# A change to a kernel

A Trainium2 kernel in raw Bass for eight cores. Each change is traced through the code before it is run; then its result is given, and at the end why.

## The inputs

From the reference program:

~~~python
kernel_name = 'mk_recurrent_d2_jaxref_1024_f71ae9'
~~~

The reference program's inputs, by name, type and shape, before any split over the cores:

~~~text
L0_attn_x: float32 [8, 2048, 1024]
L0_attn_Wz: float32 [1024, 1024]
L0_attn_bz: float32 [1024]
L0_attn_Wh: float32 [1024, 1024]
L0_attn_bh: float32 [1024]
L0_ffn_w_gate: int32 [3072, 1024]
L0_ffn_w_up: int32 [3072, 1024]
L0_ffn_w_down: int32 [1024, 3072]
L1_attn_W_qkv: float32 [3072, 1024]
L1_ffn_W_r: float32 [1024, 1024]
L1_ffn_W_k: float32 [1024, 1024]
L1_ffn_W_v: float32 [1024, 1024]
L1_ffn_mu_r: float32 [1024]
L1_ffn_mu_k: float32 [1024]
~~~

## The kernel

This version passes the check below. Parts that the changes do not touch are left out, as marked.

~~~python
import collections
import contextlib
import numpy as np
import ml_dtypes
import concourse.bass as bass
import concourse.mybir as mybir
from concourse.bass_utils import run_bass_kernel_spmd
F32 = mybir.dt.float32
BF16 = mybir.dt.bfloat16
F16 = mybir.dt.float16
I32 = mybir.dt.int32
AF = mybir.ActivationFunctionType
# ... lines 13 to 16 left out
NC8, NM, NT = 8, 24, 16
# ... lines 18 to 24 left out
XRK = X1 + 16384
TMP = XRK + 16384
WR = TMP + 8192
ZZ = WR + 8192
ST = ZZ + 10240
SQ = ST + 2048
SB = SQ + 2048
COLS = SB + 4608
KACT, WQ, WK = HB, HB + 8192, HB + 16384
PT, PB = (HB, HB + 8192, TMP), HB + 16384
XRH, XKH = (XRK, X1), (XRK + 8192, X1 + 8192)
WD = ZZ
HS = ZZ + 6144
GG = HS + 2048
MD, ACCX, ACCQ = SB, HS, ST
RS, TS, GO, AQK = GG, HS, ZZ, ZZ
VV, YY = X1, XRK
XC, GC = WR, WR + 4096
OUTC = [ZZ + 8192, ZZ + 9216, ST, ST + 1024]
TT, WX = XRK + 8192, XRK + 4096
SBUFS = [SB, SB + 1536, SB + 3072, TMP + 2048]
SBUFS1, P5S, P5S1 = SBUFS[:3] + [ZZ + 2048], [GG, GG + 1024], [ZZ + 4096, ZZ + 5120]
# ... lines 47 to 60 stand in the diff
        self.sem, self.table, self.known, self.step, self.n = sem, table, known, step, 0
    def did(self, *key):
        self.n += self.step
        self.table[key] = self.n
        return self.step
    def at(self, *key):
        return self.table[key] if self.known else self.table.get(key, 1)
# ... lines 68 to 71 left out
def emit(tables, known):
    nc = bass.Bass("TRN2", target_bir_lowering=False, dynamic_dma_scratch_size=8192)
    te, ve, se, po, sy = nc.tensor, nc.vector, nc.scalar, nc.gpsimd, nc.sync
    def din(name, shape, dt):
        return nc.dram_tensor(name, shape, dt, kind="ExternalInput").ap()
# ... lines 77 to 96 left out
    S = es.enter_context(nc.sbuf_tensor("S", [128, COLS], BF16))
    ones = es.enter_context(nc.sbuf_tensor("ones", [128, 128], BF16))
    ident = es.enter_context(nc.sbuf_tensor("ident", [128, 128], F16))
    CB = es.enter_context(nc.sbuf_tensor("CB", [128, 64], F32))
    BN = es.enter_context(nc.sbuf_tensor("BN", [128, 16 * 12], F32))
    MV = es.enter_context(nc.sbuf_tensor("MV", [128, 64], F32))
# ... lines 103 to 106 left out
    def hf16(col, n):
        return S[:, col:col + n].bitcast(F16)
    def fp(col, n):
        return S[:, col:col + 2 * n].bitcast(F32)
    def ps(b, n=512):
        return PS[:, b * 512:b * 512 + n]
# ... lines 113 to 116 left out
    def count(name, step=1):
# ... lines 118 to 120 left out
    tr, gate, up, down, zed, hid = [count("pe_" + n) for n in ("tr", "gate", "up", "down", "zed", "hid")]
    sums, kay, ar, vee, fold = [count("pe_" + n) for n in ("sums", "kay", "ar", "vee", "fold")]
    yproj, score, attn = [count("pe_" + n) for n in ("yproj", "score", "attn")]
    prod = count("pe_prod")
    eps_set, bn, aggr, vnorm, vcopy, htile = [count("v_" + n) for n in ("eps", "bn", "aggr", "norm", "copy", "htile")]
    nbz, zhalf, bterm, aterm, scan, carry = [count("v_" + n) for n in ("nbz", "zhalf", "bterm", "aterm", "scan", "carry")]
    sg, xone, allx, allq, hi, lo = [count("v_" + n) for n in ("sg", "xone", "allx", "allq", "hi", "lo")]
    mub, musq, var, cent, xnone = [count("v_" + n) for n in ("mub", "musq", "var", "cent", "xnone")]
    edf, emul, edge, mixr, mixk = [count("v_" + n) for n in ("edf", "emul", "edge", "mixr", "mixk")]
    gprod, ycopy, vvcopy, smax, nmax, omul, oadd = [
        count("v_" + n) for n in ("gprod", "ycopy", "vvcopy", "smax", "nmax", "omul", "oadd")]
    tee, wsum, mid, c22, kact1 = [count("v_" + n) for n in ("tee", "wsum", "mid", "c22", "kact")]
    amean, astat, anorm, acopy, sil = [count("a_" + n) for n in ("mean", "stat", "norm", "copy", "sil")]
    gsil, tanh, square, lnv, rstd1 = [count("a_" + n) for n in ("gsil", "tanh", "square", "lnv", "rstd1")]
    relu, kact, rtanh, gout, fcopy = [count("a_" + n) for n in ("relu", "kact", "rtanh", "gout", "fcopy")]
# ... lines 136 to 138 left out
    accx, accq, pcent, mdf = [count("p_" + n) for n in ("accx", "accq", "cent", "mdf")]
# ... lines 140 to 143 left out
    place = tables.setdefault("banks", {})
    before = {}
    wseq, ends, step = [], [], 0
    for h in range(2):
        for m in range(4):
            wseq += [("g", h, m), ("u", h, m)]
            ends += [step + PLAIN[h].index((m, 1))] * 2
        step += 8
        for i, (kind, _, p) in enumerate(UNITS[h]):
# ... lines 153 to 162 stand in the diff
    for o in range(NC8):
        wseq += [("v", 0, o), ("r", 0, o)]
        ends += [step + o, step + o]
    step += NC8
    wseq += [("k", 1, o) for o in range(4)]
    ends += [step + o for o in range(4)]
    step += 4
    for i, (kind, _, p) in enumerate(UNITS1):
        wseq += [(kind, 1, 2 * p), (kind, 1, 2 * p + 1)]
        ends += [step + i, step + i + 1]
    wpos = {key: k for k, key in enumerate(wseq)}
# ... lines 174 to 176 left out
    for k, (kind, _, _) in enumerate(wseq):
        q = min(range(12 if kind in "gu" else 8), key=lambda q: (holder[q], q))
        slots.append(q)
        held.append(holder[q])
        holder[q] = k
# ... lines 182 to 188 stand in the diff
        kind, h, i = wseq[k]
        if kind in "gu" and i < 4:
            return up.sem, up.at(h, i, 1)
        if (kind, h, i // 2) in ORDER:
            return prod.sem, prod.at(4 if i % 2 else 2, kind, h, i // 2)
        if kind in "zh":
            return hid.sem, hid.at(h, i, 1)
        return (kay.sem, kay.at(h, i)) if kind == "k" else (vee.sem, vee.at(h, i))
# ... lines 197 to 205 stand in the diff
        kind, h, p = u
        if kind == "V":
            return xn_sum(h, (3, 2, 1, 4)[n - 1], c)[:, p * 128:(p + 1) * 128]
        if n == 3 and kind != "y":
# ... lines 210 to 212 left out
        kind, h, p = u
# ... lines 214 to 218 left out
    def t_part(u, n, c):
        kind, h, _ = u
        if kind == "y":
            return xn_sum(0, n, c)
        if kind == "V":
            return bf(WVS + (n - 1) * 2048 + c * 512, 512)
# ... lines 225 to 231 stand in the diff
        kind, h, p = u
        if kind == "y":
            return [(2 * p + a, s) for a in range(2) for s in range(2)]
        if kind == "V":
            return [(8 * h + p + 4 * a, s) for a in range(2) for s in range(2)]
        return [(h, 2 * p + a, s) for a in range(2) for s in range(2)]
    def place_of(u, n):
        return place[(u, (0, 2, 3, 1)[n])]
# ... lines 240 to 254 stand in the diff
    def xb_tile(i):
        return hf16(XRK + (i % 4) * 1024, 1024)
    def normed(i):
        return (anorm.sem, anorm.at(i)) if i in ACT_NORMS else (vnorm.sem, vnorm.at(i))
    def xb_read(i):
        return (tr.sem, tr.at(i)) if i < 8 else (l_xn[i % 4].sem, l_xn[i % 4].at(i))
# ... lines 261 to 263 left out
        return (acopy.sem, acopy.at(i)) if i in ACT_COPIES else (vcopy.sem, vcopy.at(i))
    def xn_span(h, c, s):
        return hf16(XN + h * 8192 + c * 1024 + s * 512, 512)
    def xn_half(h):
        return chunks(hf16(XN + h * 8192, 8192), 8)
    def xn_tile(tt, c):
        return hf16(XN + (tt // 8) * 8192 + c * 1024 + (tt % 8) * 128, 128)
    def h_span(m, s):
# ... lines 272 to 277 stand in the diff
        return bf(HS + n * 512, 512)
    stats1 = [(fp(ST, 512), fp(ST + 1024, 512)), (fp(SQ, 512), fp(SQ + 1024, 512))]
    def on_pool(h, n):
        return h == 0 or n % 2 == 1
    def centring(h, n):
        s, q = n // 4, n % 4
        x = chunks(fp(X1 + q * 4096, 2048), 2)[:, :, s * 512:(s + 1) * 512]
        mu = stats1[s][0].rearrange("p (c j) -> p c j", c=1)
        return x, bass.broadcast_tensor_aps(x, mu)[1], chunks(fp(TMP + 4096 * (n % 2), 1024), 2)
# ... lines 287 to 294 left out
    def tensor():
        free = collections.deque((b, (l_id.sem, 16)) for b in range(8))
        def take(key, bank=None):
            b, old = next(x for x in free if bank in (None, x[0]))
# ... lines 299 to 312 left out
        def transpose(i):
            te.wait_ge(*normed(i))
            b, old = take(("tr", i))
# ... lines 316 to 324 left out
        def gate_up(h, m, s, other=None):
            k = wpos["g", h, m]
            te.wait_ge(*w_here(k))
            b, old = take(("g", h, m, s))
# ... lines 329 to 334 left out
            b, old = take(("u", h, m, s))
# ... lines 336 to 338 left out
        def unit_1(u):
            if u[0] == "y":
                te.wait_ge(fcopy.sem, fcopy.at(u[2] // 2, 7))
            elif u[0] == "V":
                te.wait_ge(l_wvt.sem, l_wvt.at(7))
            else:
                te.wait_ge(*w_here(wpos[u[0], u[1], 2 * u[2]]))
            _, old = take((u, 0))
            te.wait_ge(*old)
            if u == ("v", 1, 0):
                te.wait_ge(kact.sem, kact.at(1, 3))
            product((u, 0), True, [(a_tile(u, 0, c), b_span(u, c, 0)) for c in range(4)]).then_inc(prod.sem, prod.did(1, *u))
            take((u, 1))
            _, old = take((u, 2))
            te.wait_ge(*old)
            if u[0] == "V":
                te.wait_ge(tee.sem, tee.at("n", u[1], 3))
            else:
                te.wait_ge(wsum.sem, wsum.at(4, *u))
            te.wait_ge(*tee_here(u, 1))
            product((u, 2), True, [(s_slice(u, 1, c), t_part(u, 1, c)) for c in range(4)]).then_inc(
                prod.sem, prod.did(5, *u))
        def unit_2(u):
            te.wait_ge(seed1.sem, seed1.at(*u))
            if u == ("v", 1, 0):
                te.wait_ge(kact1.sem, kact1.at(1, 6, 1))
                te.wait_ge(kact.sem, kact.at(1, 7, 1))
            product((u, 0), False, [(a_tile(u, 0, 4 + c), b_span(u, 4 + c, 0)) for c in range(4)]).then_inc(
                prod.sem, prod.did(2, *u))
            give((u, 0), *block_read(u, 0))
            te.wait_ge(*tee_here(u, 2))
            product((u, 1), False, [(s_slice(u, 2, c), t_part(u, 2, c)) for c in range(4)]).then_inc(
                prod.sem, prod.did(6, *u))
        def unit_3(u):
            te.wait_ge(mid.sem, mid.at(*u))
            if u[0] != "V":
                te.wait_ge(wsum.sem, wsum.at(3, *u))
            te.wait_ge(*tee_here(u, 3))
            product((u, 1), False, [(s_slice(u, 3, c), t_part(u, 3, c)) for c in range(4)]).then_inc(
                prod.sem, prod.did(7, *u))
            take((u, 3))
            product((u, 2), False, [(s_slice(u, 4, c), b_span(u, 4 + c, 1)) for c in range(4)]).then_inc(prod.sem, prod.did(3, *u))
            give((u, 2), *block_read(u, 1))
        def unit_4(u):
            te.wait_ge(seed3.sem, seed3.at(*u))
            te.wait_ge(*tee_here(u, 4))
            product((u, 3), False, [(a_tile(u, 1, 4 + c), t_part(u, 4, c)) for c in range(4)]).then_inc(
                prod.sem, prod.did(4, *u))
            give((u, 1), *block_read(u, 3))
# ... lines 388 to 394 stand in the diff
            if m0 == 0:
                te.wait_ge(l_d[kd % 2].sem, l_d[kd % 2].at(kd))
                b, old = take(("d", h, e, s))
                te.wait_ge(*old)
            for m in range(m0, m1):
                if e == 0 and m == NM - 2:
                    te.wait_ge(htile.sem, htile.at(h, NM - 1, 1 - s))
                    te.wait_ge(htile.sem, htile.at(h, NM - 1, s))
                ins = te.matmul(ps(place["d", h, e, s]), bf(WD + (kd % 2) * 3072 + m * 128, 128), h_span(m, s),
                                start=(m == 0), stop=(m == NM - 1), skip_group_check=True)
            if m1 == NM:
                ins.then_inc(down.sem, down.did(h, e, s))
                give(("d", h, e, s), gsil.sem, gsil.at(h, e, s))
        def zed_hid(h, e):
            k = wpos["z", h, e]
            te.wait_ge(*w_here(k))
            te.wait_ge(*w_here(k + 1))
            for s in range(2):
                b, old = take(("z", h, e, s))
                give(("z", h, e, s), tanh.sem, tanh.at(h, e, s))
                te.wait_ge(*old)
                mms(b, [(w_tile(k, c), xn_span(h, c, s)) for c in range(NC8)]).then_inc(zed.sem, zed.did(h, e, s))
                b, old = take(("h", h, e, s))
                give(("h", h, e, s), bterm.sem, bterm.at(h, e, s))
                te.wait_ge(*old)
                mms(b, [(w_tile(k + 1, c), xn_span(h, c, s)) for c in range(NC8)]).then_inc(hid.sem, hid.did(h, e, s))
        def norm_sums(h, i):
            te.wait_ge(lo.sem, lo.at(h, i))
            for s in range(2):
                b, old = take(("sum", h, i, s))
# ... lines 425 to 428 left out
        def both_spans(key, k, col, done, *reader):
# ... lines 430 to 432 left out
            for s in range(2):
                b, old = take((*key, s), first + s)
# ... lines 435 to 439 left out
        def y_unit(e, q):
            te.wait_ge(fcopy.sem, fcopy.at(e // 4, 7))
            b, old = take(("Y", e, q))
# ... lines 443 to 464 left out
        def av_unit(q, dc, lo=0, hi=512):
# ... lines 466 to 469 left out
            b, old = take(("o", q, dc, lo))
# ... lines 471 to 483 left out
        for h in range(2):
# ... lines 485 to 493 left out
            us = UNITS[h]
            for i, u in enumerate(us):
                unit_1(u)
                if i:
                    unit_3(us[i - 1])
                unit_2(u)
                if i:
                    unit_4(us[i - 1])
            down_part(h, 0, 0, 0, 5)
            unit_3(us[-1])
            down_part(h, 0, 0, 5, 8)
# ... lines 505 to 512 stand in the diff
        te.wait_ge(mixk.sem, mixk.at(0, 7))
        for o in range(NC8):
            k = wpos["k", 0, o]
            te.wait_ge(*w_here(k))
            both_spans(("k", 0, o), k, XKH[0], kay, relu.sem, relu.at(0, o))
            if o in (2, 3):
                norm_sums(1, o - 2)
        for o in range(NC8):
# ... lines 521 to 523 left out
            both_spans(("r", 0, o), k + 1, XRH[0], ar, rtanh.sem, rtanh.at(0, o))
            te.wait_ge(kact.sem, kact.at(0, 7))
            both_spans(("v", 0, o), k, KACT, vee, gprod.sem, gprod.at(0, o))
        te.wait_ge(mixk.sem, mixk.at(1, 7))
        for o in range(4):
            k = wpos["k", 1, o]
            te.wait_ge(*w_here(k))
            both_spans(("k", 1, o), k, XKH[1], kay, relu.sem, relu.at(1, o))
# ... lines 532 to 541 left out
        for hf in range(2):
            for c in range(NC8):
                b, old = take(("f", hf, c))
# ... lines 545 to 575 left out
    def vector():
# ... lines 577 to 589 left out
        def copy(i):
            dst = xn_half(i // 8)[:, :, (i % 8) * 128:(i % 8 + 1) * 128]
# ... lines 592 to 597 left out
        def block_out(u, n):
            kind, h, _ = u
# ... lines 600 to 605 left out
            elif kind == "k" and n < 2:
                ve.wait_ge(relu.sem, relu.at(h, o, s))
                ve.tensor_mul(bf(KACT + o * 1024 + s * 512, 512), r_block(n), r_block(n)).then_inc(
                    kact1.sem, kact1.did(h, o, s))
            elif kind == "y" and n < 2:
                ve.wait_ge(*block_formed(u, n))
                ve.tensor_copy(bf(YY + blocks(u)[n][0] * 2048 + s * 512, 512), c).then_inc(
                    ycopy.sem, ycopy.did(*blocks(u)[n]))
            elif kind == "V" and n < 2:
                ve.wait_ge(*block_formed(u, n))
                ve.tensor_copy(bf(VV + blocks(u)[n][0] * 1024 + s * 512, 512), c).then_inc(
                    vvcopy.sem, vvcopy.did(*blocks(u)[n]))
            elif kind == "v":
                ve.wait_ge(rtanh.sem, rtanh.at(h, o, s))
                ve.wait_ge(*block_formed(u, n))
                ve.scalar_tensor_tensor(r_block(n), r_block(n), 1.0, c, ALU.add, ALU.mult).then_inc(
                    gprod.sem, gprod.did(h, o, s))
        def subtract(x, t, n, *key):
# ... lines 624 to 626 left out
            ve.tensor_sub(t[n - 1], a, b).then_inc(tee.sem, tee.did(*key))
        def x_tees(h, n):
            x = xn_half(h)
            t = [chunks(hf16(TT + i * 2048, 2048), 4) for i in range(4)]
            if n == 1:
# ... lines 632 to 638 stand in the diff
        def mix_tees(kind, n):
            x = chunks(bf({"k": XKH, "r": XRH}[kind][1], 8192), 8)
            t = [chunks(bf(TOF[kind] + i * 2048, 2048), 4) for i in range(4)]
            if n == 1:
                done = kay if kind == "k" else ar
                ve.wait_ge(done.sem, done.at(0, 7))
                ve.wait_ge(mixk.sem, mixk.at(1, 7))
            if n in (2, 4):
                ve.wait_ge(tee.sem, tee.at(kind, n // 2))
            subtract(x, t, n, kind, n)
        def kact_tees(n, c, m):
# ... lines 650 to 658 left out
            if n in (2, 4):
                ve.wait_ge(tee.sem, tee.at("v", 1, 0) if n == 2 else tee.at("v", 2, c // 2))
            a, b = {1: (lo[:, :, 512:1024], lo[:, :, 0:512]), 2: (hi[:, :, 512:1024], t[0]),
                    3: (hi[:, :, 512:1024], lo[:, :, 512:1024]), 4: (hi[:, :, 0:512], t[1])}[n]
            ve.tensor_sub(t[n - 1], a, b).then_inc(tee.sem, tee.did("v", n, c // 2))
# ... lines 664 to 672 left out
        def wv_tees(n):
# ... lines 674 to 679 left out
            if n in (2, 4):
                ve.wait_ge(tee.sem, tee.at("w", n // 2))
            a, b, op = {1: (lo[:, :, 0:512], lo[:, :, 512:1024], ALU.subtract), 2: (hi[:, :, 512:1024], t[0], ALU.subtract),
                        3: (hi[:, :, 512:1024], lo[:, :, 512:1024], ALU.add), 4: (hi[:, :, 0:512], t[1], ALU.subtract)}[n]
            ve.tensor_tensor(t[n - 1], a, b, op).then_inc(tee.sem, tee.did("w", n))
        def y_sums(u):
# ... lines 686 to 690 left out
            if p == 0:
                ve.wait_ge(prod.sem, prod.at(4, *UNITS1[-1]))
# ... lines 693 to 698 left out
        def s_sums(u):
            if u[0] == "V":
                return
            if u[0] == "y":
                y_sums(u)
                return
            kind, h, p = u
# ... lines 706 to 713 stand in the diff
            ve.tensor_sub(s_part(u, 2), s_part(u, 1), a[:, 0:512]).then_inc(wsum.sem, wsum.did(2, *u))
            ve.tensor_sub(b[:, 0:512], a[:, 0:512], b[:, 0:512]).then_inc(wsum.sem, wsum.did(3, *u))
            ve.wait_ge(wsum.sem, wsum.at(2, *u))
            ve.tensor_sub(s_part(u, 4), a[:, 512:1024], s_part(u, 2)).then_inc(wsum.sem, wsum.did(4, *u))
        def add_p5(u, last):
            if last:
                ve.wait_ge(seed3.sem, seed3.at(*u))
                ve.tensor_add(ps(place[(u, 1)]), p5_copy(u), ps(place[(u, 1)])).then_inc(c22.sem, c22.did(*u))
            else:
                ve.wait_ge(p5copy.sem, p5copy.at(*u))
                ve.wait_ge(prod.sem, prod.at(6, *u))
                ve.tensor_add(ps(place[(u, 2)]), p5_copy(u), ps(place[(u, 1)])).then_inc(mid.sem, mid.did(*u))
        def unit_period(us, i):
            if i:
                add_p5(us[i - 1], True)
                block_out(us[i - 1], 1)
                block_out(us[i - 1], 3)
            if i < len(us):
                block_out(us[i], 0)
                add_p5(us[i], False)
            if i:
                block_out(us[i - 1], 2)
            if i + 2 < len(us):
                s_sums(us[i + 2])
# ... lines 738 to 746 stand in the diff
            ve.tensor_add(fp(ACCQ, 1024), fp(ACCQ, 1024), fp(SQ, 1024)).then_inc(allq.sem, allq.did(h))
            ve.wait_ge(allq.sem, allq.at(h))
            high_low(h, 1, fp(ACCQ, 1024))
        def high_low(h, i, a):
# ... lines 751 to 768 stand in the diff
            init = 0.0 if h == 0 else CB[:, CAR + e:CAR + e + 1]
            ve.tensor_tensor_scan(zv, av, zv, init, ALU.mult, ALU.add).then_inc(scan.sem, scan.did(h, e))
            ve.wait_ge(scan.sem, scan.at(h, e))
            if h == 0:
                ve.tensor_copy(CB[:, CAR + e:CAR + e + 1], zv[:, 1023:1024]).then_inc(carry.sem, carry.did(e))
                ve.wait_ge(carry.sem, carry.at(e))
            ve.wait_ge(gsil.sem, gsil.at(h, e, 1))
            ve.tensor_mul(zv, zv, g).then_inc(sg.sem, sg.did(h, e))
            ve.wait_ge(sg.sem, sg.at(h, e))
            ve.wait_ge(l_xt[e].sem, l_xt[e].at(h, e))
            ve.tensor_add(x1_chunk(e), zv, x1_chunk(e)).then_inc(xone.sem, xone.did(h, e))
        def norm_mean(h):
            ve.wait_ge(lo.sem, lo.at(h, 1))
            for s in range(2):
                mu, rs = stats1[s]
                ve.wait_ge(sums.sem, sums.at(h, 0, s))
                ve.tensor_scalar(mu, ps(place["sum", h, 0, s]), 1.0 / D, None, ALU.mult).then_inc(mub.sem, mub.did(h, s))
# ... lines 786 to 794 left out
        def affine(h, n):
# ... lines 796 to 801 left out
            done = pcent if on_pool(h, n) else cent
# ... lines 803 to 809 left out
        def first_column(h):
            xf = xn_half(h)[:, :, 0:1]
            dst = [chunks(bf(o, 8192), 8)[:, :, 0:1] for o in (XRH[h], XKH[h])]
# ... lines 813 to 868 left out
        for h in range(2):
            for n, (m, s) in enumerate(PLAIN[h]):
# ... lines 871 to 873 left out
                if h == 0:
# ... lines 875 to 888 left out
                    elif n == 7:
                        x_tees(0, 3)
                        ve.wait_ge(l_cb.sem, 16)
                        ve.tensor_scalar(CB[:, NBZ:NBZ + 8], CB[:, 0:8], 0.5, None, ALU.mult).then_inc(nbz.sem, nbz.did())
# ... lines 893 to 901 left out
                elif n == 5:
                    s_sums(UNITS[1][1])
            for i in range(len(UNITS[h]) + 1):
                unit_period(UNITS[h], i)
                if h == 0 and i < 16:
                    if i % 2 == 0:
                        stats(8 + i // 2)
                    else:
# ... lines 910 to 918 stand in the diff
                        ve.wait_ge(prod.sem, prod.at(4, *UNITS[1][-1]))
                        first_column(0)
                        mix(0, 0)
# ... lines 922 to 930 left out
        for o in range(NC8):
# ... lines 932 to 938 left out
            ve.wait_ge(rtanh.sem, rtanh.at(0, o))
# ... lines 940 to 979 left out
    def scalar():
        def norm(i):
# ... lines 982 to 986 left out
            se.activation(xb_tile(i), x_tile(i), AF.Identity, scale=MV[:, 32 + i:33 + i],
                          bias=MV[:, 48 + i:49 + i]).then_inc(anorm.sem, anorm.did(i))
# ... lines 989 to 995 left out
        def copy(i):
            dst = xn_half(i // 8)[:, :, (i % 8) * 128:(i % 8 + 1) * 128]
# ... lines 998 to 1007 left out
        def block_out(u, n):
            kind, h, _ = u
            o, s = blocks(u)[n][-2:]
            c = ps(place_of(u, n))
            if kind == "g":
                se.wait_ge(*block_formed(u, n))
                old = before_unit(u, 1)
                se.wait_ge(htile.sem, htile.at(*(blocks(old)[n] if old else (h, *PLAIN[h][4 + n]))))
                se.activation(sil_slot(n), c, AF.Silu, scale=1.0 / 127.0).then_inc(sil.sem, sil.did(h, o, s))
            elif kind == "k":
                old = before_unit(u, 1)
# ... lines 1019 to 1030 left out
            elif kind == "r":
                se.wait_ge(*block_formed(u, n))
                if before_unit(u, 2)[0] == "r":
                    se.wait_ge(gout.sem, gout.at(*blocks(before_unit(u, 2))[n]))
                else:
                    se.wait_ge(*((kact.sem, kact.at(1, 7, n - 2)) if n >= 2 else (kact1.sem, kact1.at(1, 6, n))))
                se.activation(r_block(n), c, AF.Tanh, scale=0.5).then_inc(rtanh.sem, rtanh.did(h, o, s))
        def copy_out(u, n):
            kind, h, _ = u
            if kind in "yV" and n >= 2:
                o, s = blocks(u)[n]
                dst, done = (YY + o * 2048, yact) if kind == "y" else (VV + o * 1024, vact)
                se.wait_ge(*block_formed(u, n))
                se.activation(bf(dst + s * 512, 512), ps(place_of(u, n)), AF.Identity).then_inc(done.sem, done.did(o, s))
        def gate_out(u, n):
# ... lines 1046 to 1048 left out
            _, o, s = blocks(u)[n]
            se.wait_ge(gprod.sem, gprod.at(h, o, s))
            old = (o - 2, 1) if p else (6 + o, 0)
            se.wait_ge(s_g[o % 2].sem, s_g[o % 2].at(*old))
            se.activation(bf(GO + (o % 2) * 1024 + s * 512, 512), r_block(n), AF.Silu, scale=0.5).then_inc(
                gout.sem, gout.did(h, o, s))
        def unit_copies(u):
            se.wait_ge(prod.sem, prod.at(1, *u))
            se.wait_ge(*before[(u, 1)])
            se.activation(ps(place[(u, 1)]), ps(place[(u, 0)]), AF.Identity).then_inc(seed1.sem, seed1.did(*u))
# ... lines 1059 to 1066 stand in the diff
            se.wait_ge(*before[(u, 3)])
            se.activation(ps(place[(u, 3)]), ps(place[(u, 1)]), AF.Identity).then_inc(seed3.sem, seed3.did(*u))
        def unit_period(us, i):
            if i < len(us):
                unit_copies(us[i])
            if i:
                unit_seed(us[i - 1])
            if i >= 2:
                gate_out(us[i - 2], 2)
            if i:
                block_out(us[i - 1], 1)
            if i < len(us):
                block_out(us[i], 0)
            if i:
                block_out(us[i - 1], 3)
                copy_out(us[i - 1], 3)
                block_out(us[i - 1], 2)
                copy_out(us[i - 1], 2)
                gate_out(us[i - 1], 1)
                gate_out(us[i - 1], 3)
# ... lines 1087 to 1096 stand in the diff
                se.wait_ge(down.sem, down.at(h, e, s))
                if e >= 2 or h:
# ... lines 1099 to 1104 stand in the diff
                se.wait_ge(zed.sem, zed.at(h, e, s))
                if e >= 2 or h:
                    se.wait_ge(xone.sem, xone.at(*((h, e - 2) if e >= 2 else (0, 6 + e))))
                se.activation(av[:, s * 512:(s + 1) * 512], ps(place[("z", h, e, s)]), AF.Tanh, scale=0.5,
                              bias=CB[:, NBZ + e:NBZ + e + 1]).then_inc(tanh.sem, tanh.did(h, e, s))
        def norm_roots(h):
            for s in range(2):
                rs = stats1[s][1]
                se.wait_ge(var.sem, var.at(h, s))
                se.activation(rs, rs, AF.Ln, bias=CB[:, EPS:EPS + 1]).then_inc(lnv.sem, lnv.did(h, s))
            for s in range(2):
                rs = stats1[s][1]
                se.wait_ge(lnv.sem, lnv.at(h, s))
                se.activation(rs, rs, AF.Exp, scale=-0.5).then_inc(rstd1.sem, rstd1.did(h, s))
        def softmax(j):
# ... lines 1120 to 1125 left out
            if j == 0:
                se.wait_ge(prod.sem, prod.at(4, *UNITS2[-1]))
            se.activation(pb, sc, AF.Exp, scale=QSCALE, bias=mx(j, 2), accum_out=mx(j, 3)).then_inc(
# ... lines 1129 to 1134 left out
            se.activation(pb, sc, AF.Exp, scale=QSCALE, bias=nb).then_inc(exp2.sem, exp2.did(j))
# ... lines 1136 to 1143 left out
        for h in range(2):
            for n, (m, s) in enumerate(PLAIN[h]):
# ... lines 1146 to 1150 left out
                elif h == 0 and n == 0:
                    norm(5)
                elif h == 0 and n == 1:
                    copy(4)
                    copy(5)
                    norm(6)
                elif h == 0 and n == 2:
                    copy(6)
            for i in range(len(UNITS[h]) + 1):
# ... lines 1160 to 1167 stand in the diff
        def k_square(h, o):
            rt = fp(HS, 1024)
            b = place["k", h, o, 0]
            se.wait_ge(kay.sem, kay.at(h, o))
            if o:
                se.wait_ge(kact.sem, kact.at(h, o - 1))
            elif h:
                se.wait_ge(gout.sem, gout.at(0, 7))
                se.wait_ge(vee.sem, vee.at(0, 7))
            else:
                se.wait_ge(accq.sem, accq.at(1, 6))
            se.activation(rt, PS[:, b * 512:(b + 2) * 512], AF.Relu).then_inc(relu.sem, relu.did(h, o))
            se.wait_ge(relu.sem, relu.at(h, o))
# ... lines 1181 to 1187 left out
        for o in range(NC8):
            b = place["r", 0, o, 0]
            se.wait_ge(ar.sem, ar.at(0, o))
            if o:
                se.wait_ge(gprod.sem, gprod.at(0, o - 1))
# ... lines 1193 to 1217 left out
    def gpsimd():
        def root_of(i, n=1):
            v = MV[:, i * 2:(i + n) * 2].rearrange("p (t k) -> p t k", k=2)[:, :, 1:2]
            rs, half = [MV[:, o:o + n].rearrange("p (t k) -> p t k", k=1) for o in (32 + i, 56)]
            for q in range(i, i + n):
                if q == 2:
                    po.wait_ge(astat.sem, astat.at(q))
                else:
                    po.wait_ge(aggr.sem, aggr.at(q))
            po.tensor_scalar(rs, v, EPS_LN, None, ALU.add).then_inc(veps.sem, veps.did(i))
            po.wait_ge(veps.sem, veps.at(i))
            if i == 0:
                po.wait_ge(halves.sem, halves.at())
            root.did(i + n - 1)
            root.table[(i,)] = root.n
            po.tensor_tensor(rs, rs, half, ALU.pow).then_inc(root.sem, 1)
        def norm_bias(i):
            m, f = (MV[:, 60:61], 32.0) if i == 2 else (MV[:, i * 2:i * 2 + 1], -1.0)
            po.wait_ge(root.sem, root.at(i))
            po.tensor_scalar(MV[:, 48 + i:49 + i], m, MV[:, 32 + i:33 + i], f, ALU.mult, ALU.mult).then_inc(
                nbias0.sem, nbias0.did(i))
        def w_load(k):
# ... lines 1240 to 1246 stand in the diff
                w_load(k)
                k += 1
            return k
        def join_sums(h, e):
# ... lines 1251 to 1262 stand in the diff
            a, b, t = centring(h, n)
            po.wait_ge(mub.sem, mub.at(h, n // 4))
            po.wait_ge(sums.sem, sums.at(h, 1, 1))
            if n >= 2:
                po.wait_ge(xnone.sem, xnone.at(h, n - 2))
            po.tensor_tensor(t, a, b, ALU.subtract).then_inc(pcent.sem, pcent.did(h, n))
        def differ(h, c):
            if c > 7:
                return
            po.wait_ge(xnone.sem, xnone.at(h, 7))
            if c >= 2 or h:
                po.wait_ge(mixk.sem, mixk.at(*((h, c - 2) if c >= 2 else (0, 6 + c))))
            po.tensor_tensor(difference(c), xn_half(h)[:, c, 1:1024], xn_half(h)[:, c, 0:1023],
                             ALU.subtract).then_inc(mdf.sem, mdf.did(h, c))
        def d_load(k):
            if k >= 16:
                return
            if k >= 2:
                po.wait_ge(down.sem, down.at((k - 2) // 8, (k - 2) % 8, 1))
            po.dma_start(bf(WD + (k % 2) * 3072, 3072), wd[k % 8]).then_inc(l_d[k % 2].sem, l_d[k % 2].did(k))
        def late_load(i):
            if i < 16:
                dst, src = (WK, wkn) if i % 2 else (WQ, wqn)
                po.dma_start(bf(dst + (i // 2) * 1024, 1024), src[i // 2]).then_inc(
# ... lines 1287 to 1326 left out
        k, step = 8, 0
        for h in range(2):
            for n in range(8):
                if h == 0 and n == 7:
                    po.wait_ge(up.sem, up.at(0, 3, 1))
# ... lines 1332 to 1334 left out
                step += 1
            for i in range(len(UNITS[h]) + 1):
                if h == 1 and i < 16 and i % 2 == 0:
                    centre(0, i // 2)
                k = w_loads(k, step)
                if h == 0 and i < 16 and i % 2 == 0:
                    root_of(8 + i // 2)
                step += 1
# ... lines 1343 to 1353 stand in the diff
        po.wait_ge(hid.sem, hid.at(1, 7, 1))
        for o in range(NC8):
            if o >= 4:
                for n in (2 * (o - 4), 2 * (o - 4) + 1):
                    centre(1, n)
            k = w_loads(k, step)
            late_load(o)
            step += 1
# ... lines 1362 to 1373 left out
        po.wait_ge(prod.sem, prod.at(4, *UNITS1[-1]))
# ... lines 1375 to 1380 left out
    def sync():
# ... lines 1382 to 1397 left out
        for i in range(8, NT):
            dst = xn_half(1)[:, :, (i % 8) * 128:(i % 8 + 1) * 128]
# ... lines 1400 to 1419 left out
        def p_transpose(j):
# ... lines 1421 to 1426 left out
            dst = chunks(bf(PT[q % 3], 8192), 16)[:, :, i * 128:(i + 1) * 128]
# ... lines 1428 to 1499 left out
~~~

## The check

Each version is built for the chip and then run in the instruction-level simulator with its race detector on. The run must end, and the outputs must be finite and agree with the reference within bounds. A version can fail by a data race, a semaphore race, a deadlock, NaN or inf, wrong values, a read of memory that it has not written, or a refusal by the build. The simulator fills memory that was never written with NaN and refuses most reads of bytes that still belong to an earlier tile.

## Change 1, to the kernel above

~~~diff
--- before.py
+++ after.py
@@ -47,14 +47,16 @@
 SBUFS2, P5S2 = [ST + i * 2048 for i in range(4)], [GG, GG + 1024]
 TXN, WVS = (HB, HB + 8192), HB + 16384
 RB = [HS, HS + 1024, GG, GG + 1024]
-TOF = {"g": TT, "u": TT, "k": XRK + 8192, "r": XRK, "v": TMP}
+SBUFSZ, P5SZ, ACC0 = SBUFS[:3], [XRK, XRK + 1024], XRK + 2048
+TOF = {"g": TT, "u": TT, "z": TT, "h": TT, "k": XRK + 8192, "r": XRK, "v": TMP}
 HILO = [TMP + 4096 + i * 1024 for i in range(4)]
 NBZ, BH, MUR, MUK, EPS, CAR = 32, 8, 16, 24, 40, 48
 PLAIN = [[(m, s) for s in range(2) for m in range(4)], [(m, s) for m in range(4) for s in range(2)]]
 UNITS = [[(kind, h, p) for p in range(2, NM // 2) for kind in "gu"] for h in range(2)]
 UNITS1 = [("k", 1, p) for p in range(2, 4)] + [(kind, 1, p) for p in range(4) for kind in "rv"]
 UNITS2 = [("y", 0, p) for p in range(4)] + [("V", h, i) for h in range(2) for i in range(4)]
-ORDER = {u: i for us in (*UNITS, UNITS1, UNITS2) for i, u in enumerate(us)}
+UNITSZ = [(kind, 0, p) for p in range(3) for kind in "zh"]
+ORDER = {u: i for us in (*UNITS, UNITSZ, UNITS1, UNITS2) for i, u in enumerate(us)}
 ACT_NORMS, ACT_COPIES = (0, 1, 2, 4, 5, 6), (2, 4, 5, 6)
 class Count:
     def __init__(self, sem, table, known, step=1):
@@ -153,10 +155,15 @@
             wseq += [(kind, h, 2 * p), (kind, h, 2 * p + 1)]
             ends += [step + i, step + i + 1]
         step += len(UNITS[h]) + 1
-        for e in range(NC8):
+        if h == 0:
+            for p in range(3):
+                wseq += [(kind, 0, 2 * p + a) for kind in "zh" for a in range(2)]
+                ends += [step + p] * 4
+            step += 3
+        for e in range(6 - 6 * h, NC8):
             wseq += [("z", h, e), ("h", h, e)]
-            ends += [step + e, step + e]
-        step += NC8
+            ends += [step, step]
+            step += 1
     wseq += [("k", 0, o) for o in range(NC8)]
     ends += [step + o for o in range(NC8)]
     step += NC8
@@ -182,7 +189,7 @@
     def w_col(k):
         return WR + slots[k] * 1024 if slots[k] < 8 else WX + (slots[k] - 8) * 1024
     def w_tile(k, c):
-        return (hf16 if wseq[k][0] in "gu" else bf)(w_col(k) + c * 128, 128)
+        return (hf16 if wseq[k][0] in "guzh" else bf)(w_col(k) + c * 128, 128)
     def w_here(k):
         return l_w[slots[k]].sem, l_w[slots[k]].at(k)
     def w_used(k):
@@ -197,9 +204,9 @@
     def layer1(u):
         return u in UNITS1
     def s_part(u, n):
-        sets = SBUFS2 if u[0] == "y" else SBUFS1 if layer1(u) else SBUFS
-        col = sets[ORDER[u] % 4] + (0, 512, 1536, 1024)[n - 1]
-        return (hf16 if u[0] in "gu" else bf)(col, 512)
+        sets = SBUFS2 if u[0] == "y" else SBUFS1 if layer1(u) else SBUFSZ if u[0] in "zh" else SBUFS
+        col = sets[ORDER[u] % len(sets)] + (0, 512, 1536, 1024)[n - 1]
+        return (hf16 if u[0] in "guzh" else bf)(col, 512)
     def xn_sum(h, n, c):
         return hf16(TXN[h] + (n - 1) * 2048 + c * 512, 512)
     def s_slice(u, n, c):
@@ -225,7 +232,7 @@
         return (bf if layer1(u) else hf16)(TOF[kind] + (n - 1) * 2048 + c * 512, 512)
     def b_span(u, c, s):
         kind, h, _ = u
-        if kind in "guy":
+        if kind in "guyzh":
             return xn_span(h, c, s)
         return bf({"k": XKH[1], "r": XRH[1], "v": KACT, "V": TMP}[kind] + c * 1024 + s * 512, 512)
     def blocks(u):
@@ -240,15 +247,15 @@
     def block_formed(u, n):
         return (c22.sem, c22.at(*u)) if n == 3 else (prod.sem, prod.at(n + 2, *u))
     def block_read(u, n):
-        done = {"g": sil, "u": htile, "k": relu, "r": rtanh, "v": gprod,
+        done = {"g": sil, "u": htile, "k": relu, "z": tanh, "h": bterm, "r": rtanh, "v": gprod,
                 "y": yact if n >= 2 else ycopy, "V": vact if n >= 2 else vvcopy}[u[0]]
         return done.sem, done.at(*blocks(u)[n])
     def p5_copy(u):
-        return fp((P5S2 if u in UNITS2 else P5S1 if layer1(u) else P5S)[ORDER[u] % 2], 512)
+        return fp((P5S2 if u in UNITS2 else P5S1 if layer1(u) else P5SZ if u[0] in "zh" else P5S)[ORDER[u] % 2], 512)
     def r_block(n):
         return fp(RB[n], 512)
     def before_unit(u, n):
-        us = UNITS2 if u in UNITS2 else UNITS1 if layer1(u) else UNITS[u[1]]
+        us = UNITS2 if u in UNITS2 else UNITS1 if layer1(u) else UNITSZ if u[0] in "zh" else UNITS[u[1]]
         return us[ORDER[u] - n] if ORDER[u] >= n else None
     def x_tile(i):
         return fp(X1 + (i % 8) * 2048, 1024)
@@ -272,6 +279,8 @@
         return bf(HB + m * 1024 + s * 512, 512)
     def x1_chunk(e):
         return fp(X1 + e * 2048, 1024)
+    def square_col(h, e):
+        return ACCQ if e == 0 else HS if h == 0 and e % 2 == 0 else SQ
     def mx(j, i):
         return CB[:, 56 + (j % 2) * 4 + i:57 + (j % 2) * 4 + i]
     def sil_slot(n):
@@ -388,7 +397,8 @@
             give((u, 3), *block_read(u, 2))
         def tee_here(u, n):
             kind, h, _ = u
-            return tee.sem, tee.at(*{"g": ("x", h, n), "u": ("x", h, n), "k": (kind, n), "r": (kind, n),
+            return tee.sem, tee.at(*{"g": ("x", h, n), "u": ("x", h, n), "z": ("x", 0, n), "h": ("x", 0, n),
+                                     "k": (kind, n), "r": (kind, n),
                                      "v": ("v", n, int(n > 1)), "y": ("n", 0, n), "V": ("w", n)}[kind])
         def down_part(h, e, s, m0, m1):
             kd = h * 8 + e
@@ -505,8 +515,29 @@
             unit_4(us[-1])
             down_part(h, 0, 0, 8, NM)
             down_part(h, 0, 1, 0, NM)
-            zed_hid(h, 0)
-            for e in range(1, NC8):
+            if h:
+                zed_hid(h, 0)
+            else:
+                for p in range(3):
+                    z, hu = UNITSZ[2 * p:2 * p + 2]
+                    if p:
+                        down_part(0, 2 * p, 1, 0, NM)
+                    down_part(0, 2 * p + 1, 0, 0, NM)
+                    down_part(0, 2 * p + 1, 1, 0, NM)
+                    unit_1(z)
+                    unit_2(z)
+                    unit_1(hu)
+                    unit_3(z)
+                    unit_2(hu)
+                    unit_4(z)
+                    down_part(0, 2 * p + 2, 0, 0, 6)
+                    unit_3(hu)
+                    down_part(0, 2 * p + 2, 0, 6, 12)
+                    unit_4(hu)
+                    down_part(0, 2 * p + 2, 0, 12, NM)
+                down_part(0, 6, 1, 0, NM)
+                zed_hid(0, 6)
+            for e in range(1 if h else 7, NC8):
                 down_part(h, e, 0, 0, NM)
                 down_part(h, e, 1, 0, NM)
                 zed_hid(h, e)
@@ -632,7 +663,7 @@
                 for i in range(8 * h, 8 * h + 8):
                     ve.wait_ge(*xn_here(i))
                 if h:
-                    ve.wait_ge(prod.sem, prod.at(4, *UNITS[0][-1]))
+                    ve.wait_ge(prod.sem, prod.at(4, *UNITSZ[-1]))
             if n in (2, 4):
                 ve.wait_ge(tee.sem, tee.at("x", h, n // 2))
             subtract(x, t, n, "x", h, n)
@@ -706,8 +737,11 @@
             k = wpos[kind, h, 2 * p]
             a, b = [(bf if layer1(u) else hf16)(w_col(k + i), 1024) for i in range(2)]
             ve.wait_ge(*w_here(k + 1))
-            if before_unit(u, 4):
-                ve.wait_ge(prod.sem, prod.at(3, *before_unit(u, 4)))
+            old = before_unit(u, 3 if kind in "zh" else 4)
+            if old:
+                ve.wait_ge(prod.sem, prod.at(3, *old))
+            elif kind in "zh":
+                ve.wait_ge(prod.sem, prod.at(4, *UNITS[0][-1]))
             ve.tensor_add(s_part(u, 1), b[:, 0:512], b[:, 512:1024]).then_inc(wsum.sem, wsum.did(1, *u))
             ve.wait_ge(*w_here(k))
             ve.wait_ge(wsum.sem, wsum.at(1, *u))
@@ -738,9 +772,10 @@
         def last_sums(h):
             ve.wait_ge(xone.sem, xone.at(h, 7))
             ve.wait_ge(accx.sem, accx.at(h, 6))
-            ve.tensor_add(fp(TMP, 1024), fp(TMP, 1024), x1_chunk(7)).then_inc(allx.sem, allx.did(h))
+            acc = fp(TMP if h else ACC0, 1024)
+            ve.tensor_add(acc, acc, x1_chunk(7)).then_inc(allx.sem, allx.did(h))
             ve.wait_ge(allx.sem, allx.at(h))
-            high_low(h, 0, fp(TMP, 1024))
+            high_low(h, 0, acc)
         def last_squares(h):
             ve.wait_ge(square.sem, square.at(h, 7))
             ve.wait_ge(accq.sem, accq.at(h, 6))
@@ -751,18 +786,43 @@
             ve.tensor_copy(bf(HILO[2 * i], 1024), a).then_inc(hi.sem, hi.did(h, i))
             ve.wait_ge(hi.sem, hi.at(h, i))
             ve.tensor_sub(bf(HILO[2 * i + 1], 1024), a, bf(HILO[2 * i], 1024)).then_inc(lo.sem, lo.did(h, i))
+        def scan_bufs(e):
+            return fp(TMP + (e % 2) * 4096, 1024), fp(TMP + (e % 2) * 4096 + 2048, 1024)
+        def z_half(h, e, s):
+            av, zv = scan_bufs(e)
+            c0 = slice(s * 512, (s + 1) * 512)
+            ve.wait_ge(tanh.sem, tanh.at(h, e, s))
+            ve.tensor_scalar(zv[:, c0], av[:, c0], 0.5, 0.5, ALU.mult, ALU.add).then_inc(zhalf.sem, zhalf.did(h, e, s))
+        def b_term(h, e, s, bank):
+            zv = scan_bufs(e)[1]
+            c0 = slice(s * 512, (s + 1) * 512)
+            ve.wait_ge(zhalf.sem, zhalf.at(h, e, s))
+            ve.scalar_tensor_tensor(zv[:, c0], ps(bank), CB[:, BH + e:BH + e + 1], zv[:, c0],
+                                    ALU.add, ALU.mult).then_inc(bterm.sem, bterm.did(h, e, s))
+        def pair_terms(p):
+            z, hu = UNITSZ[2 * p:2 * p + 2]
+            add_p5(z, False)
+            z_half(0, 2 * p, 0)
+            add_p5(z, True)
+            add_p5(hu, False)
+            z_half(0, 2 * p, 1)
+            z_half(0, 2 * p + 1, 1)
+            z_half(0, 2 * p + 1, 0)
+            for n in (0, 1, 3, 2):
+                if n == 3:
+                    add_p5(hu, True)
+                ve.wait_ge(*block_formed(hu, n))
+                b_term(*blocks(hu)[n], place_of(hu, n))
         def scan_mix(h, e):
+            for s in range(2):
+                z_half(h, e, s)
+                ve.wait_ge(hid.sem, hid.at(h, e, s))
+                b_term(h, e, s, place["h", h, e, s])
+            scan_run(h, e)
+        def scan_run(h, e):
             g = bf(GG + (e % 2) * 1024, 1024)
-            av = fp(TMP + (e % 2) * 4096, 1024)
-            zv = fp(TMP + (e % 2) * 4096 + 2048, 1024)
-            for s in range(2):
-                c0 = slice(s * 512, (s + 1) * 512)
-                ve.wait_ge(tanh.sem, tanh.at(h, e, s))
-                ve.tensor_scalar(zv[:, c0], av[:, c0], 0.5, 0.5, ALU.mult, ALU.add).then_inc(zhalf.sem, zhalf.did(h, e, s))
-                ve.wait_ge(zhalf.sem, zhalf.at(h, e, s))
-                ve.wait_ge(hid.sem, hid.at(h, e, s))
-                ve.scalar_tensor_tensor(zv[:, c0], ps(place[("h", h, e, s)]), CB[:, BH + e:BH + e + 1], zv[:, c0],
-                                        ALU.add, ALU.mult).then_inc(bterm.sem, bterm.did(h, e, s))
+            av, zv = scan_bufs(e)
+            ve.wait_ge(bterm.sem, bterm.at(h, e, 0))
             ve.tensor_scalar(av, av, -0.5, 0.5 + EPS_A, ALU.mult, ALU.add).then_inc(aterm.sem, aterm.did(h, e))
             ve.wait_ge(aterm.sem, aterm.at(h, e))
             ve.wait_ge(bterm.sem, bterm.at(h, e, 1))
@@ -910,9 +970,18 @@
                         norm(8 + i // 2)
                 if h == 1 and i < 16 and i % 2:
                     affine(0, i // 2)
-            for e in range(NC8):
-                if h == 0 and e in (3, 4):
-                    for t in ((1, 2), (4, 3))[e - 3]:
+            if h == 0:
+                s_sums(UNITSZ[0])
+                s_sums(UNITSZ[1])
+                for p in range(3):
+                    pair_terms(p)
+                    for u in UNITSZ[2 * p + 2:2 * p + 4]:
+                        s_sums(u)
+                    scan_run(0, 2 * p)
+                    scan_run(0, 2 * p + 1)
+            for e in range(6 - 6 * h, NC8):
+                if h == 0:
+                    for t in ((1, 2), (4, 3))[e - 6]:
                         x_tees(1, t)
                 if h == 1:
                     if e == 0:
@@ -1059,8 +1128,10 @@
             se.wait_ge(prod.sem, prod.at(5, *u))
             if before_unit(u, 2):
                 se.wait_ge(c22.sem, c22.at(*before_unit(u, 2)))
-            elif u[1] and not layer1(u):
+            elif u in UNITS[1]:
                 se.wait_ge(sg.sem, sg.at(0, 7))
+            if u in UNITSZ[:2]:
+                se.wait_ge(*xb_read(12 + ORDER[u]))
             se.activation(p5_copy(u), ps(place[(u, 2)]), AF.Identity).then_inc(p5copy.sem, p5copy.did(*u))
         def unit_seed(u):
             se.wait_ge(prod.sem, prod.at(7, *u))
@@ -1087,10 +1158,10 @@
             if i < len(us):
                 gate_out(us[i], 0)
         def norm_square(h, e):
-            dst = fp(ACCQ, 1024) if e == 0 else fp(SQ, 1024)
+            dst = fp(square_col(h, e), 1024)
             se.wait_ge(xone.sem, xone.at(h, e))
-            if e > 1:
-                se.wait_ge(accq.sem, accq.at(h, e - 1))
+            if e > 1 + (h == 0):
+                se.wait_ge(accq.sem, accq.at(h, e - 1 - (h == 0)))
             se.activation(dst, x1_chunk(e), AF.Square).then_inc(square.sem, square.did(h, e))
         def g_silu(h, e):
             for s in range(2):
@@ -1099,6 +1170,30 @@
                     se.wait_ge(sg.sem, sg.at(*((h, e - 2) if e >= 2 else (0, 6 + e))))
                 se.activation(bf(GG + (e % 2) * 1024 + s * 512, 512), ps(place[("d", h, e, s)]), AF.Silu,
                               scale=FSCALE).then_inc(gsil.sem, gsil.did(h, e, s))
+        def z_block(u, n):
+            _, e, s = blocks(u)[n]
+            se.wait_ge(*block_formed(u, n))
+            if e >= 2:
+                se.wait_ge(xone.sem, xone.at(0, e - 2))
+            se.activation(scan_av(e)[:, s * 512:(s + 1) * 512], ps(place_of(u, n)), AF.Tanh, scale=0.5,
+                          bias=CB[:, NBZ + e:NBZ + e + 1]).then_inc(tanh.sem, tanh.did(0, e, s))
+        def scan_av(e):
+            return fp(TMP + (e % 2) * 4096, 1024)
+        def z_pair(p):
+            z, hu = UNITSZ[2 * p:2 * p + 2]
+            g_silu(0, 2 * p)
+            if p:
+                norm_square(0, 2 * p - 2)
+                norm_square(0, 2 * p - 1)
+            g_silu(0, 2 * p + 1)
+            unit_copies(z)
+            z_block(z, 0)
+            unit_copies(hu)
+            unit_seed(z)
+            z_block(z, 1)
+            z_block(z, 3)
+            z_block(z, 2)
+            unit_seed(hu)
         def z_tanh(h, e):
             av = fp(TMP + (e % 2) * 4096, 1024)
             for s in range(2):
@@ -1160,8 +1255,13 @@
                 unit_period(UNITS[h], i)
             if h == 0:
                 se.wait_ge(nbz.sem, nbz.at())
-            for e in range(NC8):
+            if h == 0:
+                for p in range(3):
+                    z_pair(p)
+            for e in range(6 - 6 * h, NC8):
                 g_silu(h, e)
+                if h == 0 and e == 6:
+                    norm_square(0, 4)
                 if e:
                     norm_square(h, e - 1)
                 z_tanh(h, e)
@@ -1240,7 +1340,7 @@
             kind, h, i = wseq[k]
             if held[k] >= 0:
                 po.wait_ge(*w_used(held[k]))
-            dst = (hf16 if kind in "gu" else bf)(w_col(k), 1024)
+            dst = (hf16 if kind in "guzh" else bf)(w_col(k), 1024)
             po.dma_start(dst, wsrc[kind][i]).then_inc(l_w[slots[k]].sem, l_w[slots[k]].did(k))
         def w_loads(k, step):
             while k < len(wseq) and (ends[held[k]] if held[k] >= 0 else 4) <= step:
@@ -1251,12 +1351,16 @@
             po.wait_ge(xone.sem, xone.at(h, e))
             if e > 1:
                 po.wait_ge(accx.sem, accx.at(h, e - 1))
-            po.tensor_tensor(fp(TMP if e == 6 else ACCX, 1024), x1_chunk(0) if e == 1 else fp(ACCX, 1024), x1_chunk(e),
+            acc = ACCX if h else ACC0
+            if h == 0 and e == 1:
+                po.wait_ge(*xb_read(14))
+                po.wait_ge(*xb_read(15))
+            po.tensor_tensor(fp(TMP if h and e == 6 else acc, 1024), x1_chunk(0) if e == 1 else fp(acc, 1024), x1_chunk(e),
                              ALU.add).then_inc(accx.sem, accx.did(h, e))
             po.wait_ge(square.sem, square.at(h, e))
             if e > 1:
                 po.wait_ge(accq.sem, accq.at(h, e - 1))
-            po.tensor_tensor(fp(ACCQ, 1024), fp(ACCQ, 1024), fp(SQ, 1024), ALU.add).then_inc(accq.sem, accq.did(h, e))
+            po.tensor_tensor(fp(ACCQ, 1024), fp(ACCQ, 1024), fp(square_col(h, e), 1024), ALU.add).then_inc(accq.sem, accq.did(h, e))
         def centre(h, n):
             if not on_pool(h, n):
                 return
@@ -1343,11 +1447,27 @@
             if h:
                 po.wait_ge(prod.sem, prod.at(4, *UNITS[1][-1]))
                 differ(0, 0)
-            for e in range(NC8):
+            if h == 0:
+                for p in range(3):
+                    if p == 2:
+                        join_sums(0, 1)
+                    d_load(2 * p + 2)
+                    if p == 2:
+                        join_sums(0, 2)
+                    d_load(2 * p + 3)
+                    k = w_loads(k, step)
+                    step += 1
+            for e in range(6 - 6 * h, NC8):
                 if h:
                     differ(0, e + 1)
+                elif e == 6:
+                    join_sums(0, 3)
+                else:
+                    join_sums(0, 5)
                 d_load(h * 8 + e + 2)
-                if e > 1:
+                if h == 0 and e == 6:
+                    join_sums(0, 4)
+                elif e > 1:
                     join_sums(h, e - 1)
                 k = w_loads(k, step)
                 step += 1
~~~

### Trace

1. Hunks in order.
- Constants: `SBUFSZ` (SB, SB+1536, SB+3072), `P5SZ` (XRK, XRK+1024), `ACC0` (XRK+2048), `TOF` for z and h, `UNITSZ` (6 units), `ORDER`.
- `wseq`/`ends`: half 0 gets three pairs of 4 tiles, then e=6,7.
- Weight tiles of z and h become fp16 (`w_tile`, `w_load`).
- Helpers: `s_part`, `b_span`, `block_read`, `p5_copy`, `before_unit`, `square_col`, `tee_here`.
- Tensor queue: pair loop mixed with `down_part`.
- Vector: `x_tees(1)` wait, `s_sums` waits, `last_sums` on ACC0, `scan_mix` split, `pair_terms`, loop.
- Scalar: xb waits on p5 copies, `norm_square` two buffers, `z_pair`, loop.
- Pool: `join_sums` on ACC0, squares through `square_col`, loop.

2. Addresses. fp(…,512) is 1024 columns, so P5SZ covers XRK..XRK+2048 and ACC0 XRK+2048..4096. `xb_tile(i)` is XRK+(i%4)*1024: tiles 12, 13 lie under P5SZ, and 14, 15 under ACC0. WX starts at XRK+4096 and TT at XRK+8192, so neither is touched. The waits `xb_read(12 + ORDER[u])` for orders 0 and 1, and `xb_read(14)`, `xb_read(15)` at `join_sums(0, 1)`, name the transpose loads that read those tiles. Order 2 onward waits `c22` of the unit two before, which is the last reader of that copy. Closed.

3. SB sets. `ORDER % 3` with offsets 0, 512, 1024; n=3 is read from the weight tile b. Orders 0–2 wait `prod.at(4, *UNITS[0][-1])`, the last older reader. Orders 3–5 wait `prod.at(3, …)` of three units before, and product 3 uses `s_slice(u, 4, c)`, the last s slice on the queue. In half 1, `s_sums(UNITS[1][0])` has no earlier unit to wait for. Could it overwrite a sum of UNITSZ? The vector queue has already passed `ve.wait_ge(prod.sem, prod.at(4, *UNITSZ[-1]))` in `x_tees(1, 1)` at e=6. Closed; the same line protects TT.

4. Weights. With S the step after the units, ends are S, S+1, S+2 for pairs (four tiles each), S+3, S+4 for e=6,7. Pool adds three steps and then two: equal. Eight slots hold pairs 0 and 1. Their holders are g/u tiles with ends at most S-1, so both are loaded before S. Pair 2 replaces pair 0 at Pool's p=0; e=6,7 replace pair 1 at p=1. `w_used` finds ("z",0,p) in ORDER: even tile `prod` 2, odd tile 4, the last readers. ("z",0,6) falls through to `hid`. All later half-1 z tiles use the same fp16 view for load and matmul. The DMA is issued by Pool, so a cast, if the source type differs, is legal: the Trainium skill's DMA page ties casts to GpSimd. The DRAM declarations are left out.

5. PSUM banks on the first pair, A..H free: z0=A, z1=B, z2=C; z0 is given back; hu0=D, hu1=E, hu2=F; z3=G; then z2, hu0, z1, z3 return. The down tile takes H and hu3 takes A, whose old reader is tanh of block 0. The supply never empties. The readers in `block_read` (tanh for z, bterm for hu) fit `blocks`: n=0..3 are (e,0), (e,1), (e+1,0), (e+1,1). Scalar's `unit_seed` waits `before[(u, 3)]`, and for hu3 that is its own earlier tanh.

6. Is there a cycle inside a pair? Tensor: unit_1(z), unit_2(z), unit_1(hu), unit_3(z), unit_2(hu), unit_4(z), down, unit_3(hu), unit_4(hu). Scalar: copies of z, block 0, copies of hu, seed of z, blocks 1, 3, 2, seed of hu. Vector: mid of z, z_half, c22 of z, mid of hu. Product 7 of hu needs mid of hu, which needs p5copy and product 6 of hu, both issued before unit_3(hu). seed3 of z needs product 7 of z, which needs mid of z. Block 3 of z needs c22, which needs seed3, already issued by scalar. No cycle.

7. Down loads and sums. p=0: `d_load(2)` waits down(0,0,1), queued before the pairs; `d_load(3)` waits down(0,1,1). Both precede `w_loads`, which waits on pair 0's products, and the interleaved down(0,2,0) needs only load 2. p=2: `join_sums(0, 1)` needs xone 1 and square 1 (scalar, z_pair(1)). Then load 6 waits down(0,4,1). `join_sums(0, 2)` needs square 2, issued in z_pair(2) before `norm_square(0, 3)`, which waits accq(0,1), already made. e=6: join 3, load 8, join 4, with square 4 waiting accq 2 and square 5 accq 3. e=7: join 5, load 9, join 6. Joins 1..6 each occur once, in order. Closed.

8. Scan split. `tanh` and `zhalf` are produced as (e,0), (e,1), (e+1,1), (e+1,0), and `bterm` in block order 0, 1, 3, 2. Each `b_term` waits its `zhalf`, so both halves of av have been read before `aterm` overwrites it, and `scan_run` waits both bterms. zv of e is reused only after tanh, which waits `xone.at(0, e - 2)`. The first av/zv also overlie SBUFS slot 3 at TMP+2048, last read before product 4 of UNITS[0][-1], earlier on the PE queue than the z products that tanh waits for. Closed.

9. HS. Even squares of half 0 now go to HS (ZZ+6144..8192), formerly ACCX. `norm_square(0, 4)` waits accq 2 and (0,6) accq 4: correct for two buffers. Odd ones in SQ wait accq e-2. Next writer of HS: the gate silu of half 1 through `sil_slot`, whose plain part is left out. Previously the last HS read there was accx(0,6); now it is the accq(0,6) add, the following Pool instruction. `norm_square(0, 7)` also used to wait accq(0,6) and now waits accq(0,5). If the unseen wait names accx, or leans on that dropped wait, silu may race the add. The visible analogue, `k_square`, guards HS with `accq.at(1, 6)`, which would suffice, but that is not this line. It stays open.

10. ACC0 at the end: `last_sums` waits accx(0,6), adds chunk 7 and splits into HILO at TMP+4096. HILO overlies the scan buffers of e=7, free after xone 7. Mix writes XRK only in half 1, after product 4 of UNITS[1][-1], later on the same vector queue. Closed.

11. Weighing. No printed line yields a fault. The riskiest new access is the square of e=6 in HS, read by Pool's accq(0,6) against half 1's silu, whose guard is unseen; a race there would be the first suspect. The other new accesses are closed by the waits traced above, `xb_read`, `prod.at(4, *UNITSZ[-1])` and the `c22` waits among them. The forecast is a pass, with that reservation.

Verdict before the run: it passes the check (chance of passing: 64 in 100).

### Result

The version passed the check. It also gave the right result on a Trainium2 chip.

## Why change 1 passed

A near version failed with a data race:

~~~text
RaceCondition: Single-core race (core 0)
WRITE(S) without proper synchronization with prior op READ(S) that updates s_l_xn0 to 32, but this WRITE only waited on s_l_xn0 >= 16. The prior op is SDMA packets on HWDGE queue of SP (qSPDynamicHW) engines 0,1,2,3,4,5,6,7,8,9,10,11,12,13,14,15 (#23 on engine 0).
Prior Instruction I-11541 :  SP DmaTransposeAnt out=[dt.float16@S_set+8704:[[109056, 128], [1024, 8], [1, 128]]] in=[dt.float16@S_set+57344:[[109056, 128], [1, 1024]]] tile_src_rows=16 tile_src_cols=128  update:S[s_l_xn0]+=16
[cut]
~~~

From that version to this one:

~~~diff
--- before.py
+++ after.py
@@ -1131,4 +1131,6 @@
             elif u in UNITS[1]:
                 se.wait_ge(sg.sem, sg.at(0, 7))
+            if u in UNITSZ[:2]:
+                se.wait_ge(*xb_read(12 + ORDER[u]))
             se.activation(p5_copy(u), ps(place[(u, 2)]), AF.Identity).then_inc(p5copy.sem, p5copy.did(*u))
         def unit_seed(u):
@@ -1351,4 +1353,7 @@
                 po.wait_ge(accx.sem, accx.at(h, e - 1))
             acc = ACCX if h else ACC0
+            if h == 0 and e == 1:
+                po.wait_ge(*xb_read(14))
+                po.wait_ge(*xb_read(15))
             po.tensor_tensor(fp(TMP if h and e == 6 else acc, 1024), x1_chunk(0) if e == 1 else fp(acc, 1024), x1_chunk(e),
                              ALU.add).then_inc(accx.sem, accx.did(h, e))
~~~

The weakest point is the new use of `XRK` as scratch in half 0. `P5SZ` puts the first two copies at `XRK` and `XRK+1024`, exactly where `xb_tile(12)` and `xb_tile(13)` lie. `ACC0` covers tiles 14 and 15. Those tiles are read by DMA transposes, and no other printed line makes the first two copies wait for their completion. `se.wait_ge(*xb_read(12 + ORDER[u]))` orders the first two copies after them; later copies follow through `c22`. For the accumulator, `po.wait_ge(*xb_read(14))` and `po.wait_ge(*xb_read(15))` do it.

The near version lacked these lines. Its message shows a transpose raising `s_l_xn0` to 32, the second on that semaphore: tiles 8 and 12 share it, so it is tile 12. Its destination, 8192 + 4·128 = 8704, agrees if `XN`, whose line is left out, is 0; its source, column 57344, is `XRK`, counted back from `COLS` = 109056, the row step in the message. The writer had waited only for 16, which is tile 8. The message, cut here, does not name that write; of the printed writes to those columns, the first after tile 12 is the copy of `("z", 0, 0)` into `p5_copy`, which the added Scalar line now holds. That tiles 13 to 15 race without the waits is not run.

The rule comes from the message and from the DMA page of the Trainium skill: a transfer is finished only when its full semaphore count has arrived. Before the change, no printed line of half 0 put scratch over tiles 12 to 15; the printed `mix` comes after `x_tees(1, 1)` has waited for `xn_here`.

The trace in hindsight. The forecast was right. Step 2 decided it: it matched `P5SZ` and `ACC0` to tiles 12 to 15 and named the waits that close them.

Step 9: "Even squares of half 0 now go to HS" is false for e=0, which `square_col` sends to `ACCQ`; only 2, 4 and 6 use `HS`. In the same step, "Odd ones in SQ wait accq e-2" is false for e=1, which has no such wait; 3, 5 and 7 do.

Step 9's doubt about the next writer of `HS` rested on left-out lines. The pass settles it for the simulator's detector; the right result on the chip does not prove the order. Step 4 left the DRAM declarations unseen, and step 5 assumed all banks free at the start. Step 3 calls product 4 of `UNITS[0][-1]` "the last older reader" of the SB sets, but that product reads a weight tile and `TT`; the last reader is product 3 of `UNITS[0][-2]`, earlier on the same queue, so the wait still covers it. Step 8 says that the first av/zv overlie `SBUFS` slot 3; only zv, at TMP+2048, does, since av ends there.

To carry over. When a change reuses a staging buffer as scratch, list the last DMA read of each overlapped tile and check that the new writer is ordered after that read's completion, for which an earlier tile's count on the same semaphore is not enough.
